# A change to a kernel

A Trainium2 kernel in raw Bass. Each change is traced through the code before it is run; then its result is given, and at the end why.

## The inputs

From the reference program:

~~~python
kernel_name = 'mk_decoder_postln_d2_seqx_r8_4d0361'
~~~

The reference program's inputs, by name, type and shape:

~~~text
x: float32 [4, 256, 128]
ctx_1024: float32 [4, 256, 128]
L0_attn_Wq: float32 [128, 1024]
L0_attn_bq: float32 [1024]
L0_attn_Wk: float32 [128, 1024]
L0_attn_bk: float32 [1024]
L0_attn_Wv: float32 [128, 1024]
L0_attn_bv: float32 [1024]
L0_attn_Wo: float32 [1024, 128]
L0_attn_bo: float32 [128]
L0_xattn_Wq: float32 [128, 1024]
L0_xattn_Wkv: float32 [128, 2048]
L0_xattn_Wo: float32 [1024, 128]
L0_xattn_null_kv: float32 [2, 64]
L0_xattn_q_scale: float32 [64]
L0_xattn_k_scale: float32 [64]
L0_xattn_ln_in_g: float32 [128]
L0_xattn_ln_in_b: float32 [128]
L0_xattn_ln_ctx_g: float32 [128]
L0_xattn_ln_ctx_b: float32 [128]
L0_xattn_ln_out_g: float32 [128]
L0_xattn_ln_out_b: float32 [128]
L0_ffn_ln1_g: float32 [128]
L0_ffn_ln1_b: float32 [128]
L0_ffn_ln2_g: float32 [128]
L0_ffn_ln2_b: float32 [128]
L0_ffn_Wq: float32 [128, 128]
L0_ffn_bq: float32 [128]
L0_ffn_Wk: float32 [128, 128]
L0_ffn_bk: float32 [128]
L0_ffn_Wv: float32 [128, 128]
L0_ffn_bv: float32 [128]
L0_ffn_Wp: float32 [128, 128]
L0_ffn_bp: float32 [128]
L0_ffn_gate_W: float32 [128, 8]
L0_ffn_gate_b: float32 [8]
L0_ffn_exp_W1: float32 [8, 128, 512]
L0_ffn_exp_b1: float32 [8, 512]
L0_ffn_exp_W2: float32 [8, 512, 128]
L0_ffn_exp_b2: float32 [8, 128]
L1_attn_Wq: float32 [128, 128]
L1_attn_bq: float32 [128]
L1_attn_Wk: float32 [128, 128]
L1_attn_bk: float32 [128]
L1_attn_Wv: float32 [128, 128]
L1_attn_bv: float32 [128]
L1_ffn_w1_w: float32 [512, 128]
L1_ffn_w1_s: float32 [512]
L1_ffn_w2_w: float32 [512, 128]
L1_ffn_w2_s: float32 [512]
L1_ffn_h1_w: float32 [512, 512]
L1_ffn_h1_s: float32 [512]
L1_ffn_h2_w: float32 [512, 512]
L1_ffn_h2_s: float32 [512]
L1_ffn_w3_w: float32 [128, 512]
L1_ffn_w3_s: float32 [128]
~~~

## The kernel

This version passes the check below. Parts that the changes do not touch are left out, as marked.

~~~python
from contextlib import ExitStack
import concourse.bass as bass
from concourse import mybir
F32 = mybir.dt.float32
BF16 = mybir.dt.bfloat16
I32 = mybir.dt.int32
U32 = mybir.dt.uint32
ALU = mybir.AluOpType
ACT = mybir.ActivationFunctionType
AX = mybir.AxisListType
B, S, D = 4, 256, 128
P = 128
NC = B * S // P
CB = S // P
H, A = 16, 64
PAIRS = H // 2
HD = D // H
E, FF = 8, 4 * D
FILL = [1, 1, 1, 1, 2, 3, 2]
ARENA = 40000
FC = FF // P
LN_EPS = 1e-5
NORM_EPS = 1e-12
MASKED = 1e30
COLS = {}
# ... lines 26 to 30 left out
NCOLS = sum(w for _, w in COLS.values())
ROWS = {}
for _n, _w in [("A_bo", D), ("B_out_g", D), ("B_out_b", D), ("B_nk", A), ("B_qsr", A), ("B_ksr", A), ("C_bp", D), ("M_gb", E), ("D_b", 3 * D),
               ("F_s3", D)]:
    ROWS[_n] = (sum(w for _, w in ROWS.values()), _w)
NROWS = sum(w for _, w in ROWS.values())
class Chain:
    def __init__(self, eng, sem, base=0):
        self.eng, self.sem, self.base, self.n = eng, sem, base, 0
    def done(self, ins):
        self.n += 1
        ins.then_inc(self.sem, 1)
    def mark(self, ins):
        self.done(ins)
        return self.n
    def after(self, mark):
        self.eng.wait_ge(self.sem, self.base + mark)
    def step(self, ins):
        self.done(ins)
        self.eng.wait_ge(self.sem, self.base + self.n)
def decoder(nc, t):
    ctx = ExitStack()
    with ctx:
        def sb(name, shape, dt=F32):
            return ctx.enter_context(nc.sbuf_tensor(name, shape, dt))
        def sem(name):
            return ctx.enter_context(nc.semaphore(name))
        RING = 4
        ring = ctx.enter_context(nc.psum_tensor("ring", [P, RING, 512], F32))
        ptb = ctx.enter_context(nc.psum_tensor("ptb", [P, CB, 512], F32))
        obank = ctx.enter_context(nc.psum_tensor("obank", [P, 512], F32))
        misc = ctx.enter_context(nc.psum_tensor("misc", [P, 512], F32))
        x_res = sb("x_res", [P, NC, D])
        ctx_tok = sb("ctx_tok", [P, NC, D])
        cols = sb("cols", [P, NCOLS])
        rows = sb("rows", [P, NROWS])
        ident = sb("ident", [P, P])
        CONSTS = [-0.5, LN_EPS, float(A) ** 0.5, -float(A) ** 0.5]
# ... lines 69 to 74 left out
        def col(name, i=0, lo=0, hi=P):
            o = COLS[name][0] + i
            return cols[lo:hi, o:o + 1]
        def row(name):
            o, w = ROWS[name]
            return rows[:, o:o + w]
        def rowb(name, n):
            return row(name).unsqueeze(1).broadcast_to([P, n, ROWS[name][1]])
        st = sb("st", [P, NC, 6])
        mv = sb("mv", [P, NC, 2])
        veps = sb("veps", [P, NC])
        rstd = sb("rstd", [P, NC])
        xn_all = sb("xn_all", [P, NC * P])
        hat = sb("hat", [P, NC, D])
        y = sb("y", [P, CB, D])
        y2, xhat = sb("y2", [P, CB, D]), sb("xhat", [P, CB, D])
        scrap = sb("scrap", [P, 1])
        topi, iot, iof = sb("topi", [P, NC, E], U32), sb("iot", [P, E], I32), sb("iof", [P, E])
        arena = sb("arena", [P, ARENA])
        taken = [0]
        def take(shape):
            lo, n = taken[0], 1
            for d in shape[1:]:
                n *= d
            taken[0] += n
            assert taken[0] <= ARENA
            names = "abcd"[:len(shape) - 1]
            return arena[0:shape[0], lo:lo + n].rearrange(f"p ({' '.join(names)}) -> p {' '.join(names)}", **dict(zip(names, shape[1:])))
        A_wq, A_wk, A_wv = take([P, H * A]), take([P, H * A]), take([P, H * A])
        A_wo = take([P, PAIRS, D])
        B_wq, B_wkv = take([P, H * A]), take([P, 2 * H * A])
        xTa, cn_all = take([P, NC * P]), take([P, NC * P])
        ksq, qsq = take([P, CB * H, A]), take([P, PAIRS, S])
        ktok = [take([P, CB, H * A]) for i in range(2)]
# ... lines 109 to 126 left out
        lve, lrs = take([P, CB]), take([P, 2, CB])
        loadN = sem("loadN")
        loadA, loadC, loadX = sem("loadA"), sem("loadC"), sem("loadX")
        loadW = {n: sem("load_" + n) for n in ("A_wq", "A_wk", "A_wv", "A_wo", "B_wq", "B_wkv", "B_wo")}
        def ln_stats(ch, src, n):
            for i in range(n):
                ins = nc.vector.bn_stats(st[:, i, :], src(i))
            ch.step(ins)
            for i in range(n):
                ins = nc.vector.bn_aggr(mv[:, i, :], st[:, i, :])
            return ins
        def ln_power(ch, n):
            ch.step(nc.gpsimd.tensor_tensor(veps[:, 0:n], mv[:, 0:n, 1], const[:, 1, 0:n], ALU.add))
            return nc.gpsimd.tensor_tensor(rstd[:, 0:n], veps[:, 0:n], half[:, 0:n], ALU.pow)
        TL = 3
        NP = 2 * B * PAIRS
        STEPS = NP + 2 * TL + 8
        extras = {s: [] for s in range(STEPS)}
        dve_extras = {s: [] for s in range(STEPS)}
        pool_extras = {s: [] for s in range(STEPS)}
        ssq_at = {}
        for bb in range(2 * B):
            s0, b, cross = PAIRS * bb, bb % B, bb >= B
            for r in range(4):
                extras[s0 - 4 + r if bb else (1, 2, 3, 3)[r]].append(("V", bb, r))
                if cross:
                    extras[s0 - 10 + r].append(("K", b, r))
                    extras[s0 - 8 + r].append(("Q", b, r))
                    ssq_at[s0 - 6 + r] = (b, r)
            if cross:
                dve_extras[s0 - 6].append(("ksum", b))
                for r in range(4):
                    pool_extras[s0 - 6 + r].append(("khat", b, r))
                dve_extras[s0 - 2].append(("qsum", b))
                dve_extras[s0 + 9].append(("pnt", b))
                extras[s0 + 11].append(("pnT", b, 0))
            else:
                extras[s0 + 17].append(("X", b, 0))
                dve_extras[s0 + 15].append(("xnorm", b))
            for c in range(CB):
                extras[s0 + 12 + c].append(("out", bb, c))
            if cross:
                dve_extras[s0 + 15].append(("norm2", b))
                dve_extras[s0 + 17].append(("cnorm", b))
                extras[s0 + (22 if b < B - 1 else 19)].append(("CX", b, 0))
        dve_extras[5].append(("ctx_norm", 0))
        dve_extras[6].append(("ctx_hat", 0))
        extras[8].append(("C", 0, 0))
        extras[9].append(("C", 1, 0))
        dve_extras[8].append(("null_value", 0))
        dve_extras[9].append(("null_key", 0))
        extras[10].append(("NV", 0, 0))
        misc_extras = {s: [e for e in extras[s] if e[0] not in ("V", "K", "Q")] for s in extras}
        ring_extras = {s: [e for e in extras[s] if e[0] in ("V", "K", "Q")] for s in extras}
        def nulls(b, q):
            o = 4 * PAIRS + 4 * q
            return ssn[:, b % 2, o:o + 4].rearrange("p (c h) -> p c h", c=CB)
        cst, ring_done, ring_free = sem("cst"), sem("ring_done"), sem("ring_free")
        misc_done, misc_free = sem("misc_done"), sem("misc_free")
        max_ready, norm_done, ssn_ready = sem("max_ready"), sem("norm_done"), sem("ssn_ready")
        load_first = sem("load_first")
        pt_done, pt_free, o_done, o_free = sem("pt_done"), sem("pt_free"), sem("o_done"), sem("o_free")
        khat_ready, ksum_ready = sem("khat_ready"), sem("ksum_ready")
        qsum_ready, rq_ready, pnt_ready = sem("qsum_ready"), sem("rq_ready"), sem("pnt_ready")
        var_ready, rstd_ready = sem("var_ready"), sem("rstd_ready")
        normed, B_LNS = sem("normed"), 2
        xhat_ready, c_hat_ready = sem("xhat_ready"), sem("c_hat_ready")
        cstat, crstd, chat = sem("cstat"), sem("crstd"), sem("chat")
        null_ss, null_pow, null_ready, consts_ready = sem("null_ss"), sem("null_pow"), sem("null_ready"), sem("consts_ready")
        wide_dve, wide_pool = sem("wide_dve"), sem("wide_pool")
        def pool_ln(pool, ch, n, dst, src):
            i = n % 2
            pool.wait_ge(var_ready, n + 1)
            ch.step(nc.gpsimd.tensor_tensor(lve[:, :], lmv[:, i, :, 1], const[:, 1, 0:CB], ALU.add))
            ch.step(nc.gpsimd.tensor_tensor(lrs[:, i, :], lve[:, :], half[:, 0:CB], ALU.pow))
            for c in range(CB):
                ins = nc.gpsimd.tensor_scalar(dst[:, c, :], src[:, c, :], lmv[:, i, c, 0:1], lrs[:, i, c:c + 1], ALU.subtract, ALU.mult)
            return ins
        G = 4
        NG = H // G
        NGR = B * NG
        CT = 2
        tiles = [(range(0, 4), 0), (range(0, 2), 1), (range(2, 4), 1)]
        stat_of = [0, 4, 6]
        KR, PR = 3, 4
        VW = 32
        TU = len(tiles)
        loadF = sem("loadF")
        loadE = [sem(f"loadE{e}") for e in range(E)]
        taken[0] = 0
        qTc, kTc = take([P, 2, S]), take([P, 2, S])
        kzn = take([P, KR, G, S])
        vtn = take([P, 2, CB, H, VW])
        oT4 = [take([P, S]) for i in range(2)]
        pr = take([P, PR, TU, 512])
        prT = [take([P, G, CB, S]) for i in range(2)]
        oN, oTn = take([P, 2, CB, D]), take([P, 2, S])
        nmax, nrs = take([P, NGR, 8]), take([P, NGR, 8])
        x1 = take([P, 2, CB, D])
        lmv2, lve2, lrs2 = take([P, B, CB, 2]), take([P, B, CB]), take([P, B, CB])
        ARENA_TOP = taken[0]
        M_w1, M_w2, M_b1 = take([P, E, FF]), take([P, E, FC, D]), take([P, E, FC])
        ctxT, D_w = take([P, B, S]), take([P, 3 * D])
        F_w1, F_w2 = take([P, FF]), take([P, FF])
        F_h1, F_h2, F_w3 = take([P, FC, FF]), take([P, FC, FF]), take([P, FC, D])
        mid = [take([P, FC, 512]) for i in range(2)]
        logits, top = take([P, NC, E]), take([P, NC, E])
        topf = take([P, NC, 2])
        gap, e2, w01 = take([P, NC]), take([P, NC]), take([P, NC, 2])
        wa, wb, wts = take([P, NC, E]), take([P, NC, E]), take([P, NC, E])
        wT = take([E, NC * P])
        FIRST = -3
        C_AT = NP + 1
        CSTEPS = NGR + CT + 6
        c_extras = {s: [] for s in range(FIRST, CSTEPS)}
        c_dve = {s: [] for s in range(FIRST, CSTEPS)}
        for b in range(B):
            s0 = NG * b
            c_extras[s0 - (3 if b < B - 1 else 2)].insert(0, ("QK", b))
            c_extras[s0 - 1].insert(0, ("V", b))
            c_extras[s0 + NG + CT + 2].append(("OT", b))
            c_extras[s0 + NG + CT + 3].append(("OUT", b))
            c_dve[s0 + NG + CT + 4].append(("hat", b))
            late = int(b < B - 1)
            c_extras[s0 + NG + CT + 4 + late].append(("X2", b))
            c_extras[s0 + NG + CT + 5 + late].append(("GATE", b))
        (c_ring_done, c_ring_free, c_max, c_pt_done, c_pt_free, c_o_done, c_o_free, c_ot_done, c_ot_free, c_ones, kz_dve, kz_act, kz_pool,
         c_var, c_rstd, c_xhat, c_dve_steps, c_pool_steps) = map(sem, [
             "c_ring_done", "c_ring_free", "c_max", "c_pt_done", "c_pt_free", "c_o_done", "c_o_free", "c_ot_done", "c_ot_free", "c_ones",
             "kz_dve", "kz_act", "kz_pool", "c_var", "c_rstd", "c_xhat", "c_dve_steps", "c_pool_steps"])
# ... lines 257 to 272 left out
        U = 2 * E
        HT = NC // 2
        HB = B // 2
        steps = []
        for u in range(U):
            steps.append(("mid", u, 0))
            if u:
                steps.append(("out", u - 1, 0))
        steps.append(("out", U - 1, 0))
        for hf in range(2):
            steps += [("gated", hf, i) for i in range(FC)]
            steps += [("hid1", hf, i) for i in range(FC)] + [("hid2", hf, i) for i in range(FC)]
            steps.append(("last", hf, 0))
        before = {e: [] for e in steps + [("end", 0, 0)]}
        before["out", 0, 0] += [("gate", 0, 0)]
# ... lines 288 to 303 left out
        ORDER = steps + [("end", 0, 0)]
# ... lines 305 to 308 left out
        FILLED = n
        def ln_chunks(f):
            kind, hf, i = f
            return range(HT * hf + 2 * i, HT * hf + 2 * i + 2) if kind[2:] == "_f" else range(HT * hf, HT * hf + HT)
# ... lines 313 to 329 left out
        def xbank(f):
            return (obank, misc)[x_at[f] % 2]
        taken[0] = 0
        NT = B * (B + 1) // 2
# ... lines 334 to 341 left out
        (t_ring_done, t_ring_free, out_done, out_free, x_done, x_free, t_var, t_rstd, t_hat, gap_ready, e2_ready, wts_ready, iot_ready,
         last_done, fin_read, d_arg, d_exp, gl_ready, h_ready, silu_ready, t_dve, t_pool, stored) = map(sem, [
             "t_ring_done", "t_ring_free", "out_done", "out_free", "x_done", "x_free", "t_var", "t_rstd", "t_hat", "gap_ready", "e2_ready",
             "wts_ready", "iot_ready", "last_done", "fin_read", "d_arg", "d_exp", "gl_ready", "h_ready", "silu_ready", "t_dve", "t_pool", "stored"])
        with nc.Block() as block:
            @block.sync
            def _(sp):
                sp.dma_start(xTa[:, 0:S], t["xT"][0]).then_inc(load_first, 16)
                sp.dma_start(A_wq[:, 0:2 * P], t["A_wq"][:, 0:2 * P]).then_inc(load_first, 16)
                sp.dma_start(A_wv[:, :], t["A_wv"]).then_inc(loadW["A_wv"], 16)
                sp.dma_start(A_wq[:, 2 * P:], t["A_wq"][:, 2 * P:]).then_inc(loadW["A_wq"], 16)
                sp.dma_start(A_wk[:, 2 * P:], t["A_wk"][:, 2 * P:]).then_inc(loadW["A_wk"], 16)
                sp.dma_start(xTa[:, S:].rearrange("p (b s) -> p b s", b=B - 1), t["xT"][1:B].rearrange("b p s -> p b s")).then_inc(loadX, 16)
                sp.dma_start(x_res[:, :, :], t["x"].rearrange("(j p) d -> p j d", p=P)).then_inc(loadA, 16)
                sp.dma_start(ctx_tok[:, :, :], t["ctx"].rearrange("(j p) d -> p j d", p=P)).then_inc(loadA, 16)
                sp.dma_start(rows[:, :], t["rows"].partition_broadcast(P)).then_inc(loadA, 16)
                sp.dma_start(B_wo[:, :, :], t["B_wo"].rearrange("(a p) d -> p a d", p=P)).then_inc(loadW["B_wo"], 16)
                sp.dma_start(B_wq[:, :], t["B_wq"]).then_inc(loadW["B_wq"], 16)
# ... lines 360 to 371 left out
                for hf in range(2):
                    for i in range(2):
                        j = HT * hf + 2 * i
                        sp.wait_ge(t_hat, hat_at["ln_f", hf, i] + 2)
                        sp.dma_start(t["out"].rearrange("(j p) d -> p j d", p=P)[:, j:j + 2, :], x_res[:, j:j + 2, :]).then_inc(stored, 16)
                sp.wait_ge(stored, 64)
            @block.scalar
            def _(act):
                act.dma_start(cols[:, :], t["cols"]).then_inc(loadC, 16)
                act.dma_start(A_wk[:, 0:2 * P], t["A_wk"][:, 0:2 * P]).then_inc(load_first, 16)
                act.wait_ge(cst, 3)
                nc.scalar.activation(scrap[:, :], const[:, 0, 0:1], ACT.Exp)
# ... lines 384 to 546 left out
            def _(pe):
                def ring_bank(key):
                    n = ring_at[key]
                    if n >= RING:
                        pe.wait_ge(ring_free, n - RING + 1)
                    return ring[:, n % RING, :]
                def misc_bank(key):
                    if misc_at[key]:
                        pe.wait_ge(misc_free, misc_at[key])
                pe.wait_ge(load_first, 48)
                def t_bank(key):
                    n = t_ring_at[key]
                    if n >= RING:
                        pe.wait_ge(t_ring_free, n - RING + 1)
                    else:
                        pe.wait_ge(c_ring_free, TU * NGR)
                    return ring[:, n % RING, :]
                def narrow_step(s):
# ... lines 565 to 613 left out
                    for e in c_extras[s]:
# ... lines 615 to 623 left out
                        for c in range(CB):
# ... lines 625 to 636 left out
                            elif kind == "X2":
                                if c == 0:
                                    pe.wait_ge(c_xhat, b + 1)
                                ins = nc.tensor.transpose(out, hat[:, CB * b + c, :], ident[:, :])
                            elif kind == "GATE":
                                if c == 0:
# ... lines 643 to 645 left out
                def tail_step(step):
                    for f in before[step]:
# ... lines 648 to 665 left out
                        elif kind in ("T_c", "T_d", "T_e"):
                            n = hat_at["ln" + kind[1:], hf, 0]
                            for j in range(HT):
                                pe.wait_ge(t_hat, n + j + 1)
                                ins = nc.tensor.transpose(bank[:, j * P:(j + 1) * P], x_res[:, HT * hf + j, :], ident[:, :])
                        elif kind == "proj":
                            if i == 0:
# ... lines 673 to 682 left out
                        elif kind == "gate2":
                            pe.wait_ge(h_ready, HB * (hf + 1))
                            for k in range(HB):
                                for c in range(CB):
                                    for fc in range(CB):
                                        ins = nc.tensor.matmul(bank[:, (CB * k + c) * P:(CB * k + c + 1) * P], gl[k][:, fc, c * P:(c + 1) * P],
                                                               ctx_tok[:, CB * (HB * hf + k) + fc, :], start=fc == 0, stop=fc == CB - 1)
                        ins.then_inc(x_done, 1)
                    kind, u, i = step
# ... lines 692 to 740 left out
                for s in range(STEPS):
# ... lines 742 to 767 left out
                    for e in misc_extras[s]:
# ... lines 769 to 794 left out
                        elif kind == "C":
                            misc_bank(e)
                            pe.wait_ge(chat, 4 * b + 4)
                            for i in range(4):
                                ins = nc.tensor.transpose(misc[:, i * P:(i + 1) * P], hat[:, 4 * b + i, :], ident[:, :])
                            ins.then_inc(misc_done, 1)
                        elif kind == "NV":
                            misc_bank(e)
                            pe.wait_ge(consts_ready, 3)
# ... lines 804 to 880 left out
            def _(dve):
# ... lines 882 to 891 left out
                def ln_begin(src):
                    i = lns[0] % 2
                    for c in range(CB):
                        ins = nc.vector.bn_stats(lst[:, c, :], src[:, c, :])
                    ch.step(ins)
                    for c in range(CB):
                        ins = nc.vector.bn_aggr(lmv[:, i, c, :], lst[:, c, :])
                    ins.then_inc(var_ready, 1)
                    lns[0] += 1
                c_ch = Chain(dve, c_dve_steps)
                t_ch = Chain(dve, t_dve)
                def gate(hf):
# ... lines 904 to 906 left out
                    t_ch.step(ins)
                    nc.vector.tensor_tensor(gap[:, js], top[:, js, 1], top[:, js, 0], ALU.subtract).then_inc(gap_ready, 1)
                    for j in range(HT * hf, HT * hf + HT):
                        ins = nc.vector.max_index(topi[:, j, :], top[:, j, :], logits[:, j, :])
# ... lines 911 to 923 left out
                def half_begin(f):
                    for j in ln_chunks(f):
                        ins = nc.vector.bn_stats(st[:, j, :], x_res[:, j, :])
                    t_ch.step(ins)
                    for j in ln_chunks(f):
                        ins = nc.vector.bn_aggr(mv[:, j, :], st[:, j, :])
                    ins.then_inc(t_var, 1)
                def half_end(f):
                    dve.wait_ge(t_rstd, ln_at["ln" + f[0][2:], f[1], f[2]] + 1)
                    for j in ln_chunks(f):
                        nc.vector.tensor_scalar(x_res[:, j, :], x_res[:, j, :], mv[:, j, 0:1], rstd[:, j:j + 1], ALU.subtract, ALU.mult)\
                            .then_inc(t_hat, 1)
                def scores(hf):
                    for i in range(HB * hf, HB * hf + HB):
                        t0 = i * (i + 1) // 2
                        s3 = sc[:, t0:t0 + i + 1, :]
                        q = qkv[:, i, :, 0:D].unsqueeze(1).broadcast_to([P, i + 1, CB, D])
                        t_ch.step(nc.vector.tensor_tensor(prod[:, 0:i + 1, :, :], qkv[:, 0:i + 1, :, D:2 * D], q, ALU.mult))
                        t_ch.step(nc.vector.tensor_reduce(s3, prod[:, 0:i + 1, :, :].rearrange("p j c (h d) -> p j (c h) d", d=HD), AX.X, ALU.add))
                        t_ch.step(nc.vector.tensor_reduce(smax[:, i, :], s3.rearrange("p j x -> p x j"), AX.X, ALU.max))
                        ins = nc.vector.tensor_tensor(s3, s3, smax[:, i, :].unsqueeze(1).broadcast_to([P, i + 1, CB * H]), ALU.subtract)
                    ins.then_inc(d_arg, 1)
                def mix(hf):
# ... lines 947 to 964 left out
                    t_ch.step(nc.vector.tensor_tensor(a3, a3, ss.rearrange("p i x -> p (i x)").unsqueeze(2).broadcast_to([P, HB * CB * H, HD]),
                                                    ALU.mult))
                    xh = x_res[:, HT * hf:HT * hf + HT, :]
                    t_ch.step(nc.vector.tensor_tensor(xh, att[:, i0:i1, :].rearrange("p i (c d) -> p (i c) d", c=CB), xh, ALU.add))
                def narrow_step(s):
# ... lines 970 to 1008 left out
                    for kind, b in c_dve[s]:
                        dve.wait_ge(c_rstd, b + 1)
                        for c in range(CB):
                            ins = nc.vector.tensor_scalar(hat[:, CB * b + c, :], x1[:, b % 2, c, :], lmv2[:, b, c, 0:1], lrs2[:, b, c:c + 1],
                                                          ALU.subtract, ALU.mult)
                        ins.then_inc(c_xhat, 1)
                    for e in c_extras[s]:
                        kind, b = e
                        if kind in ("OUT", "X2", "GATE"):
                            dve.wait_ge(misc_done, misc_at[e] + 1)
                        xb = x_res[:, CB * b:CB * b + CB, :]
                        if kind == "OUT":
                            nc.vector.tensor_tensor(y[:, :, :], misc[:, 0:CB * D].rearrange("p (c d) -> p c d", c=CB),
                                                    rowb("C_bp", CB), ALU.add).then_inc(misc_free, 1)
                            dve.wait_ge(misc_free, misc_at[e] + 1)
                            c_ch.step(nc.vector.tensor_tensor(x1[:, b % 2, :, :], y[:, :, :], xb, ALU.add))
# ... lines 1025 to 1034 left out
                        elif kind == "GATE":
                            nc.vector.tensor_tensor(logits[:, CB * b:CB * b + CB, :], misc[:, 0:CB * E].rearrange("p (c e) -> p c e", c=CB),
                                                    rowb("M_gb", CB), ALU.add).then_inc(misc_free, 1)
                def tail_step(step):
                    for f in before[step]:
                        kind, hf, i = f
                        xh = x_res[:, HT * hf:HT * hf + HT, :]
                        if f in x_at:
                            if kind == "gate1":
# ... lines 1044 to 1072 left out
                        elif kind == "fin":
                            js = slice(HT * hf + 2 * i, HT * hf + 2 * i + 2)
                            dve.wait_ge(last_done, 2 * hf + i + 1)
                            nc.vector.tensor_tensor(hat[:, js, :], ptb[:, i, 0:2 * D].rearrange("p (j d) -> p j d", d=D), rowb("F_s3", 2), ALU.mult)\
                                .then_inc(fin_read, 1)
                            dve.wait_ge(fin_read, 2 * hf + i + 1)
                            t_ch.step(nc.vector.tensor_tensor(x_res[:, js, :], hat[:, js, :], x_res[:, js, :], ALU.add))
                        elif kind == "score":
                            scores(hf)
# ... lines 1082 to 1084 left out
                    if kind == "out":
                        hf = u // E
                        dve.wait_ge(out_done, u + 1)
                        for tc in range(HT):
                            j = HT * hf + tc
                            ins = nc.vector.scalar_tensor_tensor(x_res[:, j, :], ptb[:, u % 2, tc * P:(tc + 1) * P],
                                                                 wts[:, j, u % E:u % E + 1], x_res[:, j, :], ALU.mult, ALU.add)
                        ins.then_inc(out_free, 1)
                        dve.wait_ge(out_free, u + 1)
# ... lines 1094 to 1099 left out
                for s in range(STEPS):
# ... lines 1101 to 1127 left out
                        else:
                            for c in range(CB):
                                r = ring_at["S", g1, c] % RING
                                ins = nc.vector.tensor_reduce(dst[:, i1, q1, c, :], ring[:, r, :].rearrange("p (h k) -> p h k", h=2), AX.X, ALU.min)
                        if b1 < B:
                            ins.then_inc(max_ready, 1)
                        else:
                            reduced = ch.mark(ins)
                    if norm and bb >= B:
                        ch.after(summed)
                        inverted = ch.mark(nc.vector.reciprocal(rsum[:, i, q, :, :], sums[:, i, q, :, :]))
                    def normalise(k):
                        if norm:
                            a = probs[g % 4][:, k // 2, k % 2, :]
                            ins = nc.vector.tensor_scalar(a, a, rsum[:, i, q, k // 2, k % 2:k % 2 + 1], None, ALU.mult)
                            if k == 3:
                                ins.then_inc(norm_done, 1)
                    if top_ and b1 >= B:
                        if q1 == 0:
                            dve.wait_ge(rq_ready, b1 - B + 1)
                        m = mins[:, i1, q1, :, :]
                        ch.after(reduced)
                        limited = ch.mark(nc.vector.tensor_tensor(m, m, nulls(b1 - B, q1), ALU.min))
                        if norm:
                            ch.after(inverted)
                        normalise(0)
                        ch.after(limited)
                        scaled = ch.mark(nc.vector.tensor_tensor(negmax[:, i1, q1, :, :], m, prq[:, i1, q1, :, :], ALU.mult))
                        normalise(1)
                        ch.after(scaled)
                        nc.vector.tensor_tensor(pnarg[:, i1, q1, :, :], negmax[:, i1, q1, :, :], snr[:, i1, q1, :, :], ALU.add).then_inc(max_ready, 1)
                    else:
                        if norm:
                            ch.after(inverted)
                        normalise(0)
                        normalise(1)
                    normalise(2)
                    normalise(3)
                    for e in misc_extras[s]:
                        kind, b, r = e
                        if kind == "out":
                            dve.wait_ge(misc_done, misc_at[e] + 1)
                            if b < B:
                                nc.vector.tensor_tensor(y[:, r, :], misc[:, 0:D], x_res[:, CB * b + r, :], ALU.add).then_inc(misc_free, 1)
                            else:
                                nc.vector.tensor_copy(y[:, r, :], misc[:, 0:D]).then_inc(misc_free, 1)
                            if r == CB - 1:
                                dve.wait_ge(misc_free, misc_at[e] + 1)
                                ln_begin(y)
                        elif kind in ("X", "CX"):
                            gain, bias = ("B_in_g", "B_in_b") if kind == "X" else ("C_ln1_g", "C_ln1_b")
                            dve.wait_ge(misc_done, misc_at[e] + 1)
                            nc.vector.tensor_scalar(xn_all[:, b * S:(b + 1) * S], misc[:, 0:S], col(gain), col(bias), ALU.mult,
                                                    ALU.add).then_inc(misc_free, 1)
                        elif kind == "C":
                            dve.wait_ge(misc_done, misc_at[e] + 1)
                            nc.vector.tensor_scalar(cn_all[:, b * 512:(b + 1) * 512], misc[:, :], col("B_ctx_g"), col("B_ctx_b"), ALU.mult,
                                                    ALU.add).then_inc(misc_free, 1)
                        elif kind == "NV":
                            dve.wait_ge(misc_done, misc_at[e] + 1)
                            nc.vector.tensor_copy(nvwo[:, :], misc[0:H, 0:D]).then_inc(misc_free, 1)
                    for e in dve_extras[s]:
                        kind, b = e
                        xb = x_res[:, CB * (b % B):CB * (b % B) + CB, :]
                        if kind == "ctx_norm":
                            dve.wait_ge(loadA, 48)
                            ln_stats(ch, lambda i: ctx_tok[:, i, :], NC).then_inc(cstat, 1)
                            ch.step(nc.vector.tensor_tensor(x_res[:, :, :], x_res[:, :, :], rowb("A_bo", NC), ALU.add))
                        elif kind == "ctx_hat":
                            dve.wait_ge(crstd, 1)
                            for i in range(NC):
                                nc.vector.tensor_scalar(hat[:, i, :], ctx_tok[:, i, :], mv[:, i, 0:1], rstd[:, i:i + 1], ALU.subtract, ALU.mult)\
                                    .then_inc(chat, 1)
                        elif kind == "null_value":
                            ch.step(nc.vector.memset(nvz[:, :, :], 0.0))
                            flat = nvz[:, :, :].rearrange("p a h -> p (a h)")
                            n = (PAIRS - 1) * (H + 2) + 1
                            nc.vector.tensor_copy(flat[0:A, 0:n:H + 2], col("B_nv", 0, 0, A).broadcast_to([A, PAIRS]))
                            nc.vector.tensor_copy(flat[A:P, 1:1 + n:H + 2], col("B_nv", 0, A, P).broadcast_to([A, PAIRS])).then_inc(consts_ready, 1)
                            nc.vector.tensor_scalar(col("C_bq"), col("C_bq"), -float(HD) ** -0.5, None, ALU.mult)
                            nc.vector.scalar_tensor_tensor(nqk[:, :], col("B_qs"), -1.0, col("B_ks"), ALU.mult, ALU.mult)
                        elif kind == "null_key":
                            ch.step(nc.vector.tensor_tensor(nkr[:, :], row("B_nk"), row("B_nk"), ALU.mult))
                            ch.step(nc.vector.tensor_reduce(nks[:, :], nkr[:, :], AX.X, ALU.add))
                            nc.vector.tensor_scalar(nks[:, :], nks[:, :], NORM_EPS ** 2, None, ALU.max).then_inc(null_ss, 1)
                            dve.wait_ge(null_pow, 1)
                            dve.wait_ge(loadW["B_wq"], 16)
                            ch.step(nc.vector.tensor_scalar(nkr[:, :], row("B_nk"), nks[:, 0:1], -1.0, ALU.mult, ALU.mult))
                            ch.step(nc.vector.tensor_tensor(nkr[:, :], nkr[:, :], row("B_qsr"), ALU.mult))
                            ch.step(nc.vector.tensor_tensor(nkr[:, :], nkr[:, :], row("B_ksr"), ALU.mult))
                            ch.step(nc.vector.tensor_tensor(wtmp, B_wq[:, :].rearrange("p (h a) -> p h a", a=A),
                                                            nkr[:, :].unsqueeze(1).broadcast_to([P, H, A]), ALU.mult))
                            nc.vector.tensor_reduce(wnull[:, :], wtmp, AX.X, ALU.add).then_inc(null_ready, 1)
                        elif kind == "ksum":
                            dve.wait_ge(ring_free, ring_at["K", b, 3] + 1)
                            ch.step(nc.vector.tensor_reduce(kss[:, :], ksq[:, :, :], AX.X, ALU.add))
                            nc.vector.tensor_scalar(kss[:, :], kss[:, :], NORM_EPS ** 2, None, ALU.max).then_inc(ksum_ready, 1)
                        elif kind == "qsum":
                            dve.wait_ge(ssn_ready, b + 1)
                            nc.vector.tensor_scalar(rqt[:, :], ssn[:, b % 2, 0:4 * PAIRS], NORM_EPS ** 2, None, ALU.max).then_inc(qsum_ready, 1)
                        elif kind == "pnt":
                            nc.vector.tensor_tensor(pnt[:, :, :].rearrange("p c (a h) -> p a c h", h=2), pn[:, b % 2, :, :, :],
                                                    rsum[:, b % 2, :, :, :], ALU.mult).then_inc(pnt_ready, 1)
                        elif kind == "norm2":
                            dve.wait_ge(normed, B + B_LNS * b + 1)
                            ln_begin(y)
                        elif kind == "xnorm":
                            dve.wait_ge(normed, b + 1)
                            ln_begin(xb)
                        elif kind == "cnorm":
                            dve.wait_ge(normed, B + B_LNS * b + 2)
                            ln_begin(xb)
                    if s - C_AT >= FIRST:
                        narrow_step(s - C_AT)
                for s in range(STEPS - C_AT, CSTEPS):
                    narrow_step(s)
                    for step in fill.get(s, []):
                        tail_step(step)
                for step in ORDER[FILLED:]:
                    tail_step(step)
            @block.gpsimd
            def _(pool):
                nc.gpsimd.memset(ident[:, :], 0.0).then_inc(cst, 1)
                pool.wait_ge(cst, 1)
                nc.gpsimd.affine_select(out=ident[:, :], in_=ident[:, :], compare_op=ALU.not_equal, fill=1.0,
                                        base=0, pattern=[[-1, P]], channel_multiplier=1).then_inc(cst, 1)
                for k, value in enumerate(CONSTS):
                    nc.gpsimd.memset(const[:, k, :], value).then_inc(cst, 1)
                pool.wait_ge(cst, 2 + len(CONSTS))
                ch = Chain(pool, wide_pool)
                pool.wait_ge(cstat, 1)
                ln_power(ch, NC).then_inc(crstd, 1)
                pool.wait_ge(null_ss, 1)
                nc.gpsimd.tensor_tensor(nks[:, :], nks[:, :], half[:, 0:1], ALU.pow).then_inc(null_pow, 1)
                ch.step(nc.gpsimd.memset(hmask[:, :], 1.0))
                ch.step(nc.gpsimd.affine_select(out=hmask[:, :], in_=hmask[:, :], compare_op=ALU.is_ge, fill=0.0,
                                                base=0, pattern=[[-HD, H]], channel_multiplier=1))
                nc.gpsimd.affine_select(out=hmask[:, :], in_=hmask[:, :], compare_op=ALU.is_ge, fill=0.0,
                                        base=HD - 1, pattern=[[HD, H]], channel_multiplier=-1)
                ch.step(nc.gpsimd.memset(causal[:, :], 0.0))
                nc.gpsimd.affine_select(out=causal[:, :], in_=causal[:, :], compare_op=ALU.is_ge, fill=MASKED,
                                        base=0, pattern=[[-1, P]], channel_multiplier=1)
                nc.gpsimd.tensor_copy(identb[:, :], ident[:, :])
                lns = 0
                c_ch = Chain(pool, c_pool_steps)
                nc.gpsimd.iota(iot[:, :], [[1, E]], 0, 0).then_inc(iot_ready, 1)
                pool.wait_ge(iot_ready, 1)
                nc.gpsimd.tensor_copy(iof[:, :], iot[:, :]).then_inc(iot_ready, 1)
                t_ch = Chain(pool, t_pool)
                def narrow_step(s):
                    if s == FIRST:
                        c_ch.step(nc.gpsimd.memset(vtn[:, :, :, :, HD:], 0.0))
                        nc.gpsimd.memset(vtn[:, :, :, :, HD], 1.0).then_inc(c_ones, 1)
                    if -1 <= s < NGR - 1:
                        g = s + 1
                        b, h = g // NG, G * (g % NG) + 1
                        pool.wait_ge(misc_free, misc_at["QK", b] + 1)
                        if g >= KR:
                            pool.wait_ge(c_ring_done, TU * (g - KR + 1))
                        nc.gpsimd.tensor_tensor(kzn[:, g % KR, 1:3, :], kTc[:, b % 2, :].unsqueeze(1).broadcast_to([P, 2, S]),
                                                hmask[:, h:h + 2].unsqueeze(2).broadcast_to([P, 2, S]), ALU.mult).then_inc(kz_pool, 1)
                    for kind, b in c_extras[s]:
                        if kind == "OUT":
                            pool.wait_ge(c_var, b + 1)
                            c_ch.step(nc.gpsimd.tensor_tensor(lve2[:, b, :], lmv2[:, b, :, 1], const[:, 1, 0:CB], ALU.add))
                            nc.gpsimd.tensor_tensor(lrs2[:, b, :], lve2[:, b, :], half[:, 0:CB], ALU.pow).then_inc(c_rstd, 1)
                def tail_step(step):
                    for f in before[step]:
                        if f in ln_at:
                            j, n = ln_chunks(f)[0], len(ln_chunks(f))
                            pool.wait_ge(t_var, ln_at[f] + 1)
                            t_ch.step(nc.gpsimd.tensor_tensor(veps[:, j:j + n], mv[:, j:j + n, 1], const[:, 1, 0:n], ALU.add))
                            nc.gpsimd.tensor_tensor(rstd[:, j:j + n], veps[:, j:j + n], half[:, 0:n], ALU.pow).then_inc(t_rstd, 1)
                for s in range(STEPS):
                    for kind, b, r in misc_extras[s]:
                        if kind == "out" and r == CB - 1:
                            xb = x_res[:, CB * (b % B):CB * (b % B) + CB, :]
                            if b < B:
                                pool_ln(pool, ch, lns, xb, y).then_inc(normed, 1)
                            else:
                                ch.step(pool_ln(pool, ch, lns, y2, y))
                                ch.step(nc.gpsimd.tensor_tensor(y2[:, :, :], y2[:, :, :], rowb("B_out_g", CB), ALU.mult))
                                ch.step(nc.gpsimd.tensor_tensor(y2[:, :, :], y2[:, :, :], rowb("B_out_b", CB), ALU.add))
                                nc.gpsimd.tensor_tensor(y[:, :, :], y2[:, :, :], xb, ALU.add).then_inc(normed, 1)
                            lns += 1
                    for kind, b in dve_extras[s]:
                        if kind == "ksum":
                            pool.wait_ge(ksum_ready, b + 1)
                            ch.step(nc.gpsimd.tensor_tensor(krn[:, :], kss[:, :], half[:, 0:CB * H], ALU.pow))
                        elif kind == "qsum":
                            def flat(x):
                                return x[:, b % 2, :, :, :].rearrange("p a c h -> p (a c h)")
                            pool.wait_ge(qsum_ready, b + 1)
                            ch.step(nc.gpsimd.tensor_tensor(rqt[:, :], rqt[:, :], half[:, 0:4 * PAIRS], ALU.pow))
                            nc.gpsimd.tensor_tensor(flat(prq), rqt[:, :], const[:, 2, 0:4 * PAIRS], ALU.mult)
                            ch.step(nc.gpsimd.tensor_tensor(flat(nrq), rqt[:, :], const[:, 3, 0:4 * PAIRS], ALU.mult))
                            nc.gpsimd.tensor_tensor(flat(snr), flat(nrq), ssn[:, b % 2, 4 * PAIRS:], ALU.mult).then_inc(rq_ready, 1)
                        if kind in ("xnorm", "cnorm", "norm2"):
                            xb = x_res[:, CB * (b % B):CB * (b % B) + CB, :]
                            if kind == "norm2":
                                pool_ln(pool, ch, lns, xb, y).then_inc(normed, 1)
                            else:
                                pool_ln(pool, ch, lns, xhat, xb).then_inc(xhat_ready if kind == "xnorm" else c_hat_ready, 1)
                            lns += 1
                    for kind, b, r in pool_extras[s]:
# ... lines 1333 to 1344 left out
def layout(i):
# ... lines 1346 to 1379 left out
    a["cols"] = np.concatenate([np.reshape(c[n], (P, w)) for n, (_, w) in COLS.items()], axis=1)
    r = {"A_bo": i["L0_attn_bo"], "B_out_g": i["L0_xattn_ln_out_g"], "B_out_b": i["L0_xattn_ln_out_b"],
         "B_nk": i["L0_xattn_null_kv"][0], "B_qsr": i["L0_xattn_q_scale"], "B_ksr": i["L0_xattn_k_scale"], "C_bp": i["L0_ffn_bp"], "M_gb": i["L0_ffn_gate_b"],
         "D_b": np.concatenate([i[f"L1_attn_b{k}"] for k in "qkv"]), "F_s3": i["L1_ffn_w3_s"]}
    a["rows"] = np.concatenate([r[n] for n in ROWS])
    return {k: np.ascontiguousarray(v) for k, v in a.items()}
def kernel(**inputs):
# ... lines 1387 to 1392 left out
    for name, a in layout(inputs).items():
        arrays[f"in_{name}_dram"] = a
        t[name] = nc.dram_tensor(f"in_{name}_dram", a.shape, _mybir.dt.from_np(a.dtype), kind="ExternalInput").ap()
    t["out"] = nc.dram_tensor("out_0_dram", (B * S, D), _mybir.dt.float32, kind="ExternalOutput").ap()
# ... lines 1397 to 1400 left out
~~~

## The check

Each version is built for the chip and then run in the instruction-level simulator with its race detector on. The run must end, and the outputs must be finite and agree with the reference within bounds. A version can fail by a data race, a semaphore race, a deadlock, NaN or inf, wrong values, a read of memory that it has not written, or a refusal by the build. The simulator fills memory that was never written with NaN and refuses most reads of bytes that still belong to an earlier tile. The race detector takes semaphore waits and drains, with what follows from them, as order. Queue order serves between TensorE's matmuls and transposes, except in the row-tile case below; on another engine it does not order a compute instruction's write after an earlier compute instruction's read, whatever the distance. It also counts as data races, when nothing orders them, two engines on one PSUM bank and 32-partition quadrant, reads included; two matmuls from different row tiles of one tiling mode into one bank and quadrant; and two Pool instructions in which different Q7 cores both read or both write the same 16 partitions, the cores being counted from each operand's start partition. A wait on an engine's compute instruction covers its earlier compute instructions. Most reads of SBUF or PSUM bytes last written under another tensor's name are refused, padding included.

## Change 1, to the kernel above

~~~diff
--- before.py
+++ after.py
@@ -170,12 +170,11 @@
                 dve_extras[s0 + 17].append(("cnorm", b))
                 extras[s0 + (22 if b < B - 1 else 19)].append(("CX", b, 0))
         dve_extras[5].append(("ctx_norm", 0))
-        dve_extras[6].append(("ctx_hat", 0))
         extras[8].append(("C", 0, 0))
         extras[9].append(("C", 1, 0))
-        dve_extras[8].append(("null_value", 0))
-        dve_extras[9].append(("null_key", 0))
-        extras[10].append(("NV", 0, 0))
+        dve_extras[10].append(("null_value", 0))
+        dve_extras[15].append(("null_key", 0))
+        extras[16].append(("NV", 0, 0))
         misc_extras = {s: [e for e in extras[s] if e[0] not in ("V", "K", "Q")] for s in extras}
         ring_extras = {s: [e for e in extras[s] if e[0] in ("V", "K", "Q")] for s in extras}
         def nulls(b, q):
@@ -184,14 +183,14 @@
         cst, ring_done, ring_free = sem("cst"), sem("ring_done"), sem("ring_free")
         misc_done, misc_free = sem("misc_done"), sem("misc_free")
         max_ready, norm_done, ssn_ready = sem("max_ready"), sem("norm_done"), sem("ssn_ready")
-        load_first = sem("load_first")
+        load_first, bo_added = sem("load_first"), sem("bo_added")
         pt_done, pt_free, o_done, o_free = sem("pt_done"), sem("pt_free"), sem("o_done"), sem("o_free")
         khat_ready, ksum_ready = sem("khat_ready"), sem("ksum_ready")
         qsum_ready, rq_ready, pnt_ready = sem("qsum_ready"), sem("rq_ready"), sem("pnt_ready")
         var_ready, rstd_ready = sem("var_ready"), sem("rstd_ready")
         normed, B_LNS = sem("normed"), 2
         xhat_ready, c_hat_ready = sem("xhat_ready"), sem("c_hat_ready")
-        cstat, crstd, chat = sem("cstat"), sem("crstd"), sem("chat")
+        cstat, chat = sem("cstat"), sem("chat")
         null_ss, null_pow, null_ready, consts_ready = sem("null_ss"), sem("null_pow"), sem("null_ready"), sem("consts_ready")
         wide_dve, wide_pool = sem("wide_dve"), sem("wide_pool")
         def pool_ln(pool, ch, n, dst, src):
@@ -1167,6 +1166,8 @@
                         kind, b, r = e
                         if kind == "out":
                             dve.wait_ge(misc_done, misc_at[e] + 1)
+                            if b == 0:
+                                dve.wait_ge(bo_added, 1)
                             if b < B:
                                 nc.vector.tensor_tensor(y[:, r, :], misc[:, 0:D], x_res[:, CB * b + r, :], ALU.add).then_inc(misc_free, 1)
                             else:
@@ -1192,12 +1193,6 @@
                         if kind == "ctx_norm":
                             dve.wait_ge(loadA, 48)
                             ln_stats(ch, lambda i: ctx_tok[:, i, :], NC).then_inc(cstat, 1)
-                            ch.step(nc.vector.tensor_tensor(x_res[:, :, :], x_res[:, :, :], rowb("A_bo", NC), ALU.add))
-                        elif kind == "ctx_hat":
-                            dve.wait_ge(crstd, 1)
-                            for i in range(NC):
-                                nc.vector.tensor_scalar(hat[:, i, :], ctx_tok[:, i, :], mv[:, i, 0:1], rstd[:, i:i + 1], ALU.subtract, ALU.mult)\
-                                    .then_inc(chat, 1)
                         elif kind == "null_value":
                             ch.step(nc.vector.memset(nvz[:, :, :], 0.0))
                             flat = nvz[:, :, :].rearrange("p a h -> p (a h)")
@@ -1255,8 +1250,13 @@
                     nc.gpsimd.memset(const[:, k, :], value).then_inc(cst, 1)
                 pool.wait_ge(cst, 2 + len(CONSTS))
                 ch = Chain(pool, wide_pool)
+                pool.wait_ge(loadA, 48)
+                nc.gpsimd.tensor_tensor(x_res[:, :, :], x_res[:, :, :], rowb("A_bo", NC), ALU.add).then_inc(bo_added, 1)
                 pool.wait_ge(cstat, 1)
-                ln_power(ch, NC).then_inc(crstd, 1)
+                ch.step(ln_power(ch, NC))
+                for i in range(NC):
+                    nc.gpsimd.tensor_scalar(hat[:, i, :], ctx_tok[:, i, :], mv[:, i, 0:1], rstd[:, i:i + 1], ALU.subtract, ALU.mult)\
+                        .then_inc(chat, 1)
                 pool.wait_ge(null_ss, 1)
                 nc.gpsimd.tensor_tensor(nks[:, :], nks[:, :], half[:, 0:1], ALU.pow).then_inc(null_pow, 1)
                 ch.step(nc.gpsimd.memset(hmask[:, :], 1.0))
~~~

### Trace

1. The diff, hunk by hunk.
   - Schedule: `("ctx_hat", 0)` is removed from DVE step 6. `null_value` moves from step 8 to 10 and `null_key` from 9 to 15. The `NV` misc-bank entry moves from 10 to 16.
   - Semaphores: `bo_added` is added and `crstd` removed.
   - DVE "out": when `b == 0` it waits for `bo_added` 1 before reading `x_res`.
   - DVE `ctx_norm`: it loses the `A_bo` add on `x_res`. The `ctx_hat` branch, which wrote `hat`, is gone.
   - Pool prologue: it waits for `loadA` 48, adds `A_bo` into `x_res`, waits for `cstat`, runs `ln_power`, writes eight `hat` blocks with `chat` increments, and then reaches the old `pool.wait_ge(null_ss, 1)`.

2. Numbers used below: B=4, S=256, P=128, so NC=8, CB=2, PAIRS=8. Block bb starts at s0 = 8*bb. Block 0 has "out" entries at steps 12 and 13, `("X", 0, 0)` at 17 and `("xnorm", 0)` in `dve_extras[15]`. Block 1 has "out" at 20 and 21 and xnorm at 23. Block 4 is the first cross block (s0=32), with K entries from 22 and ksum at 26.

3. Does any wait on `crstd` survive? The one printed wait, `dve.wait_ge(crstd, 1)`, goes with `ctx_hat`, and its increment goes with `ln_power(ch, NC).then_inc(crstd, 1)`. Producer and consumer leave together.

4. The `x_res` add on Pool. `loadA` takes three DMAs of 16 each (`x_res`, `ctx_tok`, `rows`), so 48 means all three have landed, the full count the Trainium skill's DMA page requires. The operands are SBUF fp32 [128, 8, 128], with `row("A_bo")` broadcast along the free dimension. Pool may read and write SBUF. All operands start at partition 0, so each Q7 core keeps its own 16 partitions.
   Who reads `x_res` next? DVE does at step 12, in `tensor_tensor(y[:, r, :], misc[:, 0:D], x_res[...])`. For b=0 it waits for `bo_added` 1 first. Blocks 1 to 3 come later on the same DVE queue, behind that wait. Pool rewrites `xb` in `pool_ln` after `var_ready`, which DVE posts after the "out" reads, so that write is ordered too.

5. The `hat` blocks on Pool. `mv` is written by DVE `bn_aggr`, the last of which carries `cstat`; the wait covers the earlier ones. `ch.step(ln_power(ch, NC))` waits for the pow before `rstd` is read. Inside, `ln_power` steps the `veps` add, so chain counts 1 and 2 are both waited for. `const` and `half` are complete by `cst` 6, assuming `half` is a view of `const` in the omitted lines. `tensor_scalar` takes [P, 1] scalars from `mv` and `rstd`, the form `pool_ln` already uses on Pool.
   PE reads with `pe.wait_ge(chat, 4 * b + 4)`, i.e. 4 and 8. Eight increments arrive. An increment on block i, waited for by PE, covers Pool's earlier instructions. Steps 8 and 9 of PE can therefore proceed, and DVE's misc waits at 8 and 9 with them.

6. The moved NV entry. `null_value` now runs at DVE step 10. PE reaches NV at step 16 and asks for `consts_ready` 3; one printed increment is in `null_value`, the others are not printed. DVE consumes NV at step 16 through `misc_done`. `misc_extras` has no other entry at step 16: outs are at 12, 13, 20, 21 and X is at 17. The misc order is computed from the list and shifts consistently, as far as the printed uses show.

7. The moved `null_key`. It increments `null_ss`, then waits for `null_pow`. Pool's part is in the prologue: `pool.wait_ge(null_ss, 1)`, before `for s in range(STEPS)`. Question: does DVE need anything from Pool's loop before `null_ss` is posted?
   DVE, in order: step 12 "out" r=0; step 13 "out" r=1 followed by `ln_begin(y)`, which posts `var_ready` 1 and does not wait for Pool; step 14 has no `dve_extras` entry; then step 15.
   The list at step 15 is filled first in the block loop by `dve_extras[s0 + 15].append(("xnorm", b))` with s0=0. Only after the loop does `dve_extras[15].append(("null_key", 0))` run. The list is `[("xnorm", 0), ("null_key", 0)]`.

8. Running it: `for e in dve_extras[s]` takes xnorm first and issues `dve.wait_ge(normed, b + 1)`, i.e. `normed` >= 1. The printed increments of `normed` all lie in Pool's main loop. The first is at Pool step 13, `pool_ln(pool, ch, lns, xb, y).then_inc(normed, 1)`. Pool has not entered that loop: it stands at `pool.wait_ge(null_ss, 1)`. The printed increment of `null_ss` is `nc.vector.tensor_scalar(nks[:, :], ...).then_inc(null_ss, 1)` inside `null_key`, which sits behind DVE's xnorm wait in program order.
   DVE waits for `normed` from Pool; Pool waits for `null_ss` from DVE. The cycle is closed on every schedule. In the earlier placement `null_key` ran at step 9, ahead of any `normed` wait, and Pool was released in time.

9. Could something else break the cycle? `normed` names the Pool layer norm and `null_ss` the DVE null-key sum. ACT and PE lines are partly left out, but neither has a printed part in producing these values. Pool's omitted lines 1333 to 1344 lie inside or behind its main loop, which is unreachable. DVE's omitted lines 1101 to 1127 run before the extras of a step; nothing printed places a `null_ss` increment there.

10. Other places, briefly. `null_key` reads `B_wq` after `loadW["B_wq"]` 16. Its scratch `wtmp` is defined in omitted lines, so its overlap with other buffers at step 15 cannot be judged; execution never reaches that write. `gate`, `kernel`, `layout`, `mix`, `narrow_step` and `tail_step` are partly left out, and the finding does not depend on them. PE and ACT may run some way past step 13 and then starve on xhat, ring or misc slots.

11. Weighing. The Pool additions in steps 4 and 5 are ordered by `loadA`, `bo_added`, `cstat`, the chain and `chat`, and no race was found there. The certain fault is the cycle of steps 7 and 8: DVE step 15 xnorm against Pool's prologue wait for `null_ss`. The forecast is a hang with DVE at `normed` >= 1 and Pool at `null_ss` >= 1.

Verdict before the run: it deadlocks (chance of passing: 3 in 100).

### Result

The version deadlocked.

~~~text
DeadlockException: Deadlock detected!
simulate(): machine quiescent with 33 timeline(s) still parked — deadlock:
  core 0 I-2130: parked on SemWait { wait: SyncWait { sync_type: semaphore, id: 122, ant_name: Some("pt_free"), wait_mode: sem_ge_imm, wait_value: Some(25), wait_reg: None }, receive_overhead_ns: 29 }
  core 0 I-338: parked on SemWait { wait: SyncWait { sync_type: semaphore, id: 116, ant_name: Some("max_ready"), wait_mode: sem_ge_imm, wait_value: Some(16), wait_reg: None }, receive_overhead_ns: 4 }
  core 0 I-5731: parked on SemWait { wait: SyncWait { sync_type: semaphore, id: 132, ant_name: Some("normed"), wait_mode: sem_ge_imm, wait_value: Some(1), wait_reg: None }, receive_overhead_ns: 7 }
[cut]
~~~

## Trying a fix

Steps 7 and 8 found this fault. I-5731, parked on `normed` at 1, matches DVE's xnorm wait at step 15. The Pool wait on `null_ss` is not in the shown part; the message is cut. A repair must put `null_key` before xnorm; step 15 can stay.

~~~diff
--- before.py
+++ after.py
@@ -174,5 +174,5 @@
         extras[9].append(("C", 1, 0))
         dve_extras[10].append(("null_value", 0))
-        dve_extras[15].append(("null_key", 0))
+        dve_extras[15].insert(0, ("null_key", 0))
         extras[16].append(("NV", 0, 0))
         misc_extras = {s: [e for e in extras[s] if e[0] not in ("V", "K", "Q")] for s in extras}
~~~

DVE reached the xnorm wait in the failing run, so it can reach `null_key` at the head of the same list. That posts `null_ss`, Pool answers with `null_pow` and enters its loop, and `normed` follows. The order of the misc bank is unchanged. The risk left is what the deadlock hid: an overlap of `wtmp` at step 15, or a consumer of `null_ready` or `consts_ready` in left-out lines. Both seem unlikely, since the cross blocks come later. Chance of passing: 85 in 100.

The patched version passed the check.

The run confirms that the cycle is gone and that no race or wrong value appears with `null_key` at the head of step 15; it was not run on a chip. The patch cures the fault and adds no wait. It gives up no part of the change: xnorm only runs behind `null_key` on DVE. The try's doubts about `wtmp` and the consumers of `null_ready` and `consts_ready` rested on left-out lines. Appending `null_key` at step 14 would be another way to mend; it was not run. The try's "must" is too strong: Pool's wait on `null_ss`, with the pow behind it, could instead be moved into Pool's main loop behind the first `normed` increment; that was not run either.

## Why change 1 failed

The rule comes from the code: each engine runs its own program in order, so a wait blocks everything behind it. Work that another engine's prologue waits for must therefore precede the first wait on that engine's main loop. Before the change, `null_key` at step 9 came ahead of xnorm at step 15 and kept this order.

A chip would hang too, since the waits are real instructions on independent engines; the Trainium skill's page on debugging hangs lists unsatisfiable semaphore waits as a cause.

The trace in hindsight. The forecast of the trace was right. Steps 7 and 8 decided it, by the append order at step 15 and the position of Pool's prologue wait. The patched version keeps the Pool `A_bo` add, the `hat` blocks, `null_value` at 10, `null_key` at step 15 and `NV` at 16, so what steps 4 to 6 and 10 left open is settled for the check. Steps 5, 6 and 10 leaned on left-out lines: `half`, the other `consts_ready` increments, `wtmp`. The run passed with `null_key` writing `wtmp` at step 15, which the failing version never reached.

To carry over. When work that releases another engine's prologue wait is moved later in a step schedule, check that it still comes before the first wait on anything that engine produces after that prologue wait, counting append order within one step's list.
